# A change to a kernel

A Trainium2 kernel in Tile for eight cores. Each change is traced through the code before it is run; then its result is given, and at the end why.

## The inputs

From the reference program:

~~~python
kernel_name = 'mk_vit_tower_d1_tok_img1024_r4_ce68cd'
~~~

The reference program's inputs, by name, type and shape, before any split over the cores:

~~~text
x: bfloat16 [16, 256, 64, 2]
L0_tok_log_dt: bfloat16 [256]
L0_tok_inv_A_real: bfloat16 [256, 64]
L0_tok_A_imag: bfloat16 [256, 64]
L0_tok_B_ri: bfloat16 [256, 64, 2]
L0_attn_norm1_g: bfloat16 [256]
L0_attn_norm1_b: bfloat16 [256]
L0_attn_qkv_w: bfloat16 [768, 256]
L0_attn_proj_w: bfloat16 [256, 256]
L0_attn_proj_b: bfloat16 [256]
L0_attn_norm2_g: bfloat16 [256]
L0_attn_norm2_b: bfloat16 [256]
L0_attn_fc1_w: bfloat16 [1024, 256]
L0_attn_fc1_b: bfloat16 [1024]
L0_attn_fc2_w: bfloat16 [256, 1024]
L0_attn_fc2_b: bfloat16 [256]
L0_ffn_Wq: bfloat16 [256, 256]
L0_ffn_routers: bfloat16 [255, 256]
L0_ffn_leaf_keys: bfloat16 [256, 256]
L0_ffn_leaf_values: bfloat16 [256, 256]
L0_ffn_Wout_w: bfloat16 [256, 256]
L0_ffn_Wout_b: bfloat16 [256]
~~~

## The kernel

This version passes the check below. Lines that stand in the diff are not repeated here, as marked.

~~~python
import numpy as np
import ml_dtypes
from concourse import mybir
F32 = mybir.dt.float32
BF = mybir.dt.bfloat16
ACT = mybir.ActivationFunctionType
ALU = mybir.AluOpType
GROUPS = [list(range(8))]
def input_shard_spec():
    c = ("core_a", "core_b", "hbm")
    return {
        "x": (None, c, None, None),
        "L0_tok_log_dt": (c,),
        "L0_tok_inv_A_real": (c, None),
        "L0_tok_A_imag": (c, None),
        "L0_tok_B_ri": (c, None, None),
    }
def _rev(v, bits):
    r = 0
    for i in range(bits):
        r |= ((v >> i) & 1) << (bits - 1 - i)
    return r
CONST_COLS = {}
def _consts():
    parts = []
    n = 0
    def put(name, a):
        nonlocal n
        CONST_COLS[name] = (n, n + a.shape[1])
        n += a.shape[1]
        parts.append(a.astype(np.float32))
    eye = np.eye(128)
    put("ident", eye)
    put("avg", np.full((128, 128), 1 / 256))
    cen = np.eye(256) - 1 / 256
    put("cen0", cen[0:128])
    put("cen1", cen[128:256])
    idx = np.arange(128) // 16
    m = (idx[:, None] == idx[None, :]).astype(np.float32)
    put("mask", np.concatenate([m, m], 1))
    pn = np.zeros((256, 256))
    for k in range(8):
        for t in range(2**k):
            pn[2**k - 1 + t, 2**k + _rev(t, k)] = 1
    put("pn0", pn[0:128])
    put("pn1", pn[128:256])
    pl = np.zeros((256, 256))
    for t in range(256):
        pl[t, _rev(t, 8)] = 1
    put("pl0", pl[0:128])
    put("pl1", pl[128:256])
    return np.concatenate(parts, 1).astype(ml_dtypes.bfloat16)
def kernel(tc, ins, outs):
    nc = tc.nc
    V, S, G, T = nc.vector, nc.scalar, nc.gpsimd, nc.tensor
    out = outs[0]
    table = _consts()
    ctab = nc.inline_tensor(table, name="const_table")
    S.add_instruction(mybir.InstLoadActFuncSet(name=nc.get_next_instruction_name(), act_func_set_id=6, ins=[], outs=[]))
    with (
        tc.sbuf_pool(name="sb", bufs=1) as sb,
        tc.psum_pool(name="ps", bufs=1) as pp,
    ):
        uid = [0]
        def sbt(shape, dt=BF, name=None):
            uid[0] += 1
            return sb.tile(shape, dt, name=name or f"t{uid[0]}", tag=name or f"t{uid[0]}")
        def bank(dt=F32, shape=None, tag="a"):
            uid[0] += 1
            return pp.tile(shape or [128, 512], dt, name=f"p{uid[0]}", tag=tag, bufs={"a": 4, "dbl": 1, "acc": 2}[tag])
        x = ins["x"]
        xin = sbt([128, 4, 128], BF, "xin")
        ain = sbt([32, 2, 2, 64], BF, "ain")
        bin_ = sbt([32, 128], BF, "bin")
        dup = lambda a: a.unsqueeze(1).to_broadcast([a.shape[0], 2, 64])
        ldt = sbt([128, 32], BF, "ldt")
        cs = sbt([128, table.shape[1]], BF, "cs")
        ld = nc.sync.dma_start
        ld(out=ain[:, 0], in_=dup(ins["L0_tok_inv_A_real"][:, :]))
# ... lines 80 to 86 stand in the diff
            return cs[:, s + a : (e if b is None else s + b)]
        wq_n = sbt([128, 6, 256], BF, "wq_n")
        ld(out=wq_n[:], in_=ins["L0_attn_qkv_w"][:, :].rearrange("(t p) c -> p t c", p=128))
        e_mask = CONST_COLS["mask"][1]
        ld(out=cs[:, 128:e_mask], in_=ctab[:, 128:e_mask])
        wp_n = sbt([128, 2, 256], BF, "wp_n")
        ld(out=wp_n[:], in_=ins["L0_attn_proj_w"][:, :].rearrange("(t p) c -> p t c", p=128))
        w1_n = sbt([128, 8, 256], BF, "w1_n")
# ... lines 95 to 100 stand in the diff
        ld(out=cs[:, e_mask:], in_=ctab[:, e_mask:])
        fq_n = sbt([128, 2, 256], BF, "fq_n")
        ld(out=fq_n[:], in_=ins["L0_ffn_Wq"][:, :].rearrange("(t p) c -> p t c", p=128))
        lv_n = sbt([128, 2, 256], BF, "lv_n")
# ... lines 105 to 110 stand in the diff
            return t
        lnh = const([128, 1], float(np.log(0.5)))
        U = sbt([128, 3, 8, 32], F32, "U")
        R = sbt([128, 3, 10, 32], F32, "R")
        P = sbt([128, 3, 6, 32], F32, "P")
        for z in (U, R):
            G.memset(z[:, 0:3:2, 0, :], 0.0)
            G.memset(z[:, 1, 0, :], 1.0)
# ... lines 119 to 140 stand in the diff
        wq = sbt([128, 2, 768], BF, "wq")
        wp = sbt([128, 2, 256], BF, "wp")
        wpc = sbt([128, 2, 256], BF, "wpc")
        w1 = sbt([128, 2, 1024], BF, "w1")
        w2 = sbt([128, 8, 256], BF, "w2")
        gc = sbt([128, 2, 257], BF, "gc")
        vw = sbt([128, 2, 256], BF, "vw")
        rp = sbt([128, 2, 256], BF, "rp")
        lvp = sbt([128, 2, 256], BF, "lvp")
        wot = sbt([128, 2, 256], BF, "wot")
        graw = sbt([128, 2, 256], BF, "graw")
        vcol = sbt([128, 20], F32, "vcol")
        vcolb = sbt([128, 12], BF, "vcolb")
        hb = sbt([128, 2], F32, "hb")
        b1col = sbt([128, 8], F32, "b1col")
        col = lambda i, kc: vcol[:, 2 * i + kc : 2 * i + kc + 1]
        def transposes(dst, srcs):
            n = len(srcs)
            pt = bank(BF, [128, 8, 128])
            for i, s_ in enumerate(srcs):
                T.transpose(out=pt[:, i, :], in_=s_, identity=ident)
            evac(dst, pt[:, 0:n, :])
        def prep():
            for kc in range(2):
                transposes(wq[:, kc, :].rearrange("p (a b) -> p a b", a=6), [wq_n[:, i, 128 * kc : 128 * kc + 128] for i in range(6)])
                yield
            pv = bank(BF, [128, 20])
            T.transpose(out=pv[:], in_=vec[:], identity=ident[0:20, 0:20])
            S.copy(vcol[:], pv[:])
            S.copy(vcolb[:], pv[:, 0:12])
            yield
            transposes(wp[:].rearrange("p k (a b) -> p (k a) b", a=2), [wp_n[:, i, 128 * kc : 128 * kc + 128] for kc in range(2) for i in range(2)])
            yield
            pt = bank()
            for kc in range(2):
                for oc in range(2):
                    T.matmul(pt[:, 256 * kc : 256 * kc + 256], lhsT=wp_n[:, oc, 128 * kc : 128 * kc + 128], rhs=C(f"cen{oc}"), start=oc == 0, stop=oc == 1)
            evac(wpc[:].rearrange("p a b -> p (a b)"), pt[:])
            yield
            for kc in range(2):
                transposes(w1[:, kc, :].rearrange("p (a b) -> p a b", a=8), [w1_n[:, i, 128 * kc : 128 * kc + 128] for i in range(8)])
                yield
            for oc in range(2):
                transposes(w2[:, :, 128 * oc : 128 * oc + 128], [w2_n[:, oc, 128 * i : 128 * i + 128] for i in range(8)])
                yield
            pr = bank()
            for e in range(2):
                T.matmul(pr[:, 256 * e : 256 * e + 256], lhsT=rt_n[:, 0, 128 * e : 128 * e + 128], rhs=C("pn0"), start=True, stop=False)
                T.matmul(pr[:, 256 * e : 256 * e + 256], lhsT=rt_n[0:127, 1, 128 * e : 128 * e + 128], rhs=C("pn1")[0:127], start=False, stop=True)
            evac(rp[:].rearrange("p a b -> p (a b)"), pr[:])
            yield
            pr = bank()
            for d in range(2):
                for k in range(2):
                    T.matmul(pr[:, 256 * d : 256 * d + 256], lhsT=lv_n[:, k, 128 * d : 128 * d + 128], rhs=C(f"pl{k}"), start=k == 0, stop=k == 1)
            evac(lvp[:].rearrange("p a b -> p (a b)"), pr[:])
            yield
            transposes(wot[:].rearrange("p d (o b) -> p (d o) b", o=2), [wo_n[:, o, 128 * d : 128 * d + 128] for d in range(2) for o in range(2)])
            yield
            pr = bank()
            for c in range(2):
                for e in range(2):
                    T.matmul(pr[:, 256 * c : 256 * c + 256], lhsT=fq_n[:, e, 128 * c : 128 * c + 128], rhs=rp[:, e, :], start=e == 0, stop=e == 1)
            evac(graw[:].rearrange("p a b -> p (a b)"), pr[:])
            yield
            pr = bank()
            for l in range(2):
                for d in range(2):
                    T.matmul(pr[:, 256 * l : 256 * l + 256], lhsT=lvp[:, d, 128 * l : 128 * l + 128], rhs=wot[:, d, :], start=d == 0, stop=d == 1)
            S.mul(vw[:].rearrange("p a b -> p (a b)"), pr[:], 1 / 256)
            yield
            pr = bank()
            for c in range(2):
# ... lines 214 to 246 stand in the diff
        S.mul(R[:, 1:3, 8, :], pb2[:], 2.0)
        S.mul(R[:, 0, 8, :], pb2[:, 1, :], -2.0)
        S.mul(P[:, 1:3, 0, :], pb2[:], 2.0)
        S.mul(P[:, 0, 0, :], pb2[:, 1, :], -2.0)
        crd = sbt([128, 16, 32], BF, "crd")
        cid = sbt([128, 16, 32], BF, "cid")
        for q, dst in enumerate((crd, cid)):
            pc = bank(BF, [128, 4, 128])
            for t in range(4):
                T.transpose(out=pc[:, t, :], in_=xd[:, t, q].rearrange("p d n -> p (d n)"), identity=ident)
            S.copy(dst[:].rearrange("p c h -> p (c h)"), pc[:].rearrange("p t c -> p (t c)"))
        w = sbt([128, 2, 32], F32, "w")
        V.tensor_mul(w[:], ai[:], hdt[:].unsqueeze(1).to_broadcast([128, 2, 32]))
        wsq = sbt([128, 2, 32], F32, "wsq")
        V.tensor_mul(wsq[:], w[:], w[:])
        ssum = sbt([128, 32], F32, "ssum")
        V.scalar_tensor_tensor(out=ssum[:], in0=wsq[:, 0, :], scalar=1.0, in1=wsq[:, 1, :], op0=ALU.add, op1=ALU.add)
        den = sbt([128, 32], F32, "den")
        V.scalar_tensor_tensor(out=den[:], in0=w[:, 0, :], scalar=2.0, in1=ssum[:], op0=ALU.mult, op1=ALU.add)
        nr = sbt([128, 32], F32, "nr")
        V.tensor_scalar(nr[:], ssum[:], -1.0, 2.0, ALU.mult, ALU.add)
        rec = sbt([128, 32], F32, "rec")
        V.reciprocal(rec[:], den[:])
        def cmul(E, dst, d0, xt, x0, n, yt, y0):
            tmp = sbt([128, 2, n, 32], F32)
            tmp2 = sbt([128, 2, n, 32], F32)
            yr = yt[:, 1:2, y0 : y0 + 1, :].to_broadcast([128, 2, n, 32])
            yi = yt[:, 2:3, y0 : y0 + 1, :].to_broadcast([128, 2, n, 32])
            E.tensor_tensor(tmp[:], xt[:, 1:3, x0 : x0 + n, :], yr, ALU.mult)
            E.tensor_tensor(tmp2[:], xt[:, 0:2, x0 : x0 + n, :], yi, ALU.mult)
            E.tensor_tensor(dst[:, 1:3, d0 : d0 + n, :], tmp[:], tmp2[:], ALU.add)
            if E is V:
# ... lines 279 to 298 stand in the diff
        PR = sbt([128, 4, 32], BF, "PR")
# ... lines 300 to 360 stand in the diff
            sq = sbt([128, 2, 256], BF, f"sq{b}")
            S.activation(sq[:], xc[:], ACT.Square)
            yield
            var = bank(F32, [128, 256])
            for j in range(2):
                T.matmul(var[:], lhsT=C("avg"), rhs=sq[:, j, :], start=j == 0, stop=j == 1)
            lnv = sbt([128, 2, 256], F32, f"lnv{b}")
# ... lines 368 to 400 stand in the diff
                for t in range(2):
# ... lines 402 to 407 stand in the diff
            for hf in range(2):
# ... lines 409 to 426 stand in the diff
            var = bank(F32, [128, 256])
            for j in range(2):
                T.matmul(var[:], lhsT=C("avg"), rhs=sq[:, j, :], start=j == 0, stop=j == 1)
            lnv = sbt([128, 256], F32, f"lnb{b}")
# ... lines 431 to 474 stand in the diff
            V.tensor_scalar(st[:, 1, :], st[:, 0, :], -4.0, 4e-5, ALU.mult, ALU.add)
            G.tensor_tensor(st[:, 2, :], st[:, 1, :], mhalf[:, 0:2], ALU.pow)
            for t in range(2):
                S.activation(th[:, t, :], lg[:, t, 0:256], ACT.Tanh, scale=st[:, 2, t : t + 1])
            V.tensor_scalar(G2[:, :, 1, :], th[:], 1.0, None, ALU.add)
            V.tensor_scalar(G2[:, :, 0, :], th[:], -1.0, 1.0, ALU.mult, ALU.add)
            yield
            prev = G2[:, :, :, 1:2].rearrange("p t s n -> p t (s n)")
            for k in range(1, 8):
                n = 2**k
                nx = sbt([128, 2, 2, n], BF, f"lp{b}{k}")
                V.tensor_tensor(nx[:], prev.unsqueeze(2).to_broadcast([128, 2, 2, n]), G2[:, :, :, n : 2 * n], ALU.mult)
# ... lines 487 to 498 stand in the diff
                for lc in range(2):
                    T.matmul(po[:], lhsT=lpT[:, lc, :], rhs=vw[:, lc, :], start=False, stop=lc == 1)
                ob = sbt([128, 256], BF, f"ob{b}{t}")
                V.tensor_tensor(ob[:], po[:], wob[:], ALU.add)
                every = sbt([128, 8, 256], BF, f"every{b}{t}")
                with tc.collective(replica_groups=GROUPS, shared_outs=[every[:]], sems=1) as cc:
                    (sem,) = cc.sems
                    inc = cc.remote_dma_broadcast_einops(every[:], ob[:], remote_sem=sem, repeat="R p f -> S p R f")
# ... lines 507 to 516 stand in the diff
~~~

## The check

Each version is built for the chip and then run in the instruction-level simulator with its race detector on. The run must end, and the outputs must be finite and agree with the reference within bounds. A version can fail by a data race, a semaphore race, a deadlock, NaN or inf, wrong values, a read of memory that it has not written, or a refusal by the build. The simulator fills memory that was never written with NaN and refuses most reads of bytes that still belong to an earlier tile. Tile gives a tile its slot at its first write; tiles of one tag take their slots in the order in which the code first writes them, while other ready work may be reordered; a deadlock over slots is found when the kernel is built.

## Change 1, to the kernel above

~~~diff
--- before.py
+++ after.py
@@ -80,7 +80,7 @@
         nc.scalar.dma_start(out=ain[:, 1], in_=dup(ins["L0_tok_A_imag"][:, :]))
         ld(out=cs[:, 0:128], in_=ctab[:, 0:128])
         nc.scalar.dma_start(out=ldt[:], in_=ins["L0_tok_log_dt"][:].unsqueeze(0).to_broadcast([128, 32]))
-        G.dma_start(out=bin_[:], in_=ins["L0_tok_B_ri"][:, :, :].rearrange("h n r -> h (n r)"))
+        ld(out=bin_[:], in_=ins["L0_tok_B_ri"][:, :, :].rearrange("h n r -> h (n r)"))
         ld(out=xin[:], in_=x[:, :, :, :].rearrange("(t c) h n r -> (c h) t (n r)", t=4))
         def C(name, a=0, b=None):
             s, e = CONST_COLS[name]
@@ -95,6 +95,10 @@
         ld(out=w1_n[:], in_=ins["L0_attn_fc1_w"][:, :].rearrange("(t p) c -> p t c", p=128))
         w2_n = sbt([128, 2, 1024], BF, "w2_n")
         ld(out=w2_n[:], in_=ins["L0_attn_fc2_w"][:, :].rearrange("(t p) c -> p t c", p=128))
+        vec = sbt([20, 128], BF, "vec")
+        for i, nme in enumerate(("norm1_g", "norm1_b", "norm2_g", "norm2_b", "proj_b", "fc2_b")):
+            ld(out=vec[2 * i : 2 * i + 2, :], in_=ins["L0_attn_" + nme][:].rearrange("(a b) -> a b", a=2))
+        ld(out=vec[12:20, :], in_=ins["L0_attn_fc1_b"][:].rearrange("(a b) -> a b", a=8))
         rt_n = sbt([128, 2, 256], BF, "rt_n")
         ld(out=rt_n[:, 0, :], in_=ins["L0_ffn_routers"][0:128, :])
         ld(out=rt_n[0:127, 1, :], in_=ins["L0_ffn_routers"][128:255, :])
@@ -105,6 +109,8 @@
         ld(out=lv_n[:], in_=ins["L0_ffn_leaf_values"][:, :].rearrange("(t p) c -> p t c", p=128))
         wo_n = sbt([128, 2, 256], BF, "wo_n")
         ld(out=wo_n[:], in_=ins["L0_ffn_Wout_w"][:, :].rearrange("(t p) c -> p t c", p=128))
+        wob = sbt([128, 256], BF, "wob")
+        ld(out=wob[:], in_=ins["L0_ffn_Wout_b"][:].unsqueeze(0).to_broadcast([128, 256]))
         def const(shape, v, dt=F32):
             t = sbt(shape, dt)
             G.memset(t[:], v)
@@ -119,22 +125,14 @@
         bd = sbt([32, 2, 2, 64], BF, "bd")
         xd = sbt([128, 4, 2, 2, 64], BF, "xd")
         ri = lambda a: a.rearrange("p (n r) -> p r n", r=2).unsqueeze(2).to_broadcast([a.shape[0], 2, 2, 64])
-        G.tensor_copy(bd[:], ri(bin_[:]))
-        for t in range(4):
-            G.tensor_copy(xd[:, t], ri(xin[:, t, :]))
-        vec = sbt([20, 128], BF, "vec")
-        for i, nme in enumerate(("norm1_g", "norm1_b", "norm2_g", "norm2_b", "proj_b", "fc2_b")):
-            G.dma_start(out=vec[2 * i : 2 * i + 2, :], in_=ins["L0_attn_" + nme][:].rearrange("(a b) -> a b", a=2))
-        G.dma_start(out=vec[12:20, :], in_=ins["L0_attn_fc1_b"][:].rearrange("(a b) -> a b", a=8))
-        wob = sbt([128, 256], BF, "wob")
-        G.dma_start(out=wob[:], in_=ins["L0_ffn_Wout_b"][:].unsqueeze(0).to_broadcast([128, 256]))
         eps5 = const([128, 1], 1e-5)
         eps6 = const([128, 1], 1e-6)
         eps10 = const([128, 1], 1e-10)
+        neg1 = const([128, 1], -1.0)
         mhalf = const([128, 4], -0.5)
+        ones = const([128, 512], 1.0, BF)
         vaug = sbt([128, 2, 2, 2, 256], BF, "vaug")
-        for b in range(2):
-            G.memset(vaug[:, b, :, :, 128:256], 1.0)
+        zp = sbt([128, 1024], BF, "zp")
         ident = C("ident")
         def evac(dst, src):
             S.copy(dst, src)
@@ -214,33 +212,55 @@
                 for e in range(2):
                     T.matmul(pr[:, 256 * c : 256 * c + 256], lhsT=C(f"cen{e}", 128 * c, 128 * c + 128), rhs=graw[:, e, :], start=e == 0, stop=e == 1)
             evac(gc[:, :, 0:256], pr[:].rearrange("p (a b) -> p a b", a=2))
-            G.memset(gc[:, :, 256:257], 1 / 256)
             yield
         prep_it = prep()
         def do_prep(n):
             for _ in range(n):
                 next(prep_it, None)
-        pbc = sbt([128, 2], F32, "pbc")
+        rows = sbt([64, 1024], F32, "rows")
+        rhi = sbt([64, 1024], BF, "rhi")
+        def bias_rows():
+            two = lambda i, kc: vcolb[:, 2 * i + kc : 2 * i + kc + 1].to_broadcast([128, 128])
+            for a in (0, 512):
+                pr = bank()
+                n = 512 if a == 0 else 256
+                for kc in range(2):
+                    T.matmul(pr[:, 0:n], lhsT=two(1, kc), rhs=wq[:, kc, a : a + n], start=kc == 0, stop=kc == 1)
+                if a == 0:
+                    S.activation(rows[:, 0:512], pr[0:64, :], ACT.Identity, bias=one1[0:64])
+                else:
+                    for kc in range(2):
+                        T.matmul(pr[:, 256:512], lhsT=two(4, kc), rhs=C(f"cen{kc}"), start=kc == 0, stop=kc == 1)
+                    S.copy(rows[:, 512:1024], pr[0:64, :])
+            G.tensor_copy(zp[0:1, :], rows[0:1, :])
+            G.tensor_copy(rhi[32:33, :], rows[32:33, :])
+            G.tensor_sub(zp[32:33, :], rows[32:33, :], rhi[32:33, :])
+            G.tensor_add(hb[:], vcol[:, 8:10], vcol[:, 10:12])
+        one1 = const([128, 1], 1.0)
         def bias_cols():
             pr = bank()
             for m in range(8):
                 for kc in range(2):
                     T.matmul(pr[:, m : m + 1], lhsT=w1[:, kc, 128 * m : 128 * m + 128], rhs=vcolb[:, 6 + kc : 7 + kc], start=kc == 0, stop=kc == 1)
-            for j in range(2):
-                for i in range(2):
-                    T.matmul(pr[:, 8 + j : 9 + j], lhsT=C(f"cen{i}", 128 * j, 128 * j + 128), rhs=vcolb[:, 8 + i : 9 + i], start=i == 0, stop=i == 1)
-            V.tensor_add(b1col[:], pr[:, 0:8], vcol[:, 12:20])
-            V.tensor_copy(pbc[:], pr[:, 8:10])
-            V.tensor_add(hb[:], vcol[:, 8:10], vcol[:, 10:12])
-            V.tensor_sub(hb[:], hb[:], pbc[:])
+            S.copy(b1raw[:], pr[:, 0:8])
+            G.tensor_add(b1col[:], b1raw[:], vcol[:, 12:20])
+        b1raw = sbt([128, 8], F32, "b1raw")
+        EN = mybir.EngineType
+        man = tc.manual_schedule(engines={EN.PE, EN.Activation, EN.DVE, EN.Pool})
+        man.__enter__()
+        V.tensor_copy(bd[:], ri(bin_[:]))
+        for t in range(4):
+            G.tensor_copy(xd[:, t], ri(xin[:, t, :]))
+        G.memset(vaug[:, :, :, :, 128:256], 1.0)
+        G.memset(gc[:, :, 256:257], 1 / 256)
         pa = bank(BF, [128, 2, 32])
         for q in range(2):
             T.transpose(out=pa[:, q, :], in_=ain[:, q].rearrange("h d n -> h (d n)"), identity=ident[0:32, 0:32])
         hdt = sbt([128, 32], F32, "hdt")
         ai = sbt([128, 2, 32], F32, "ai")
-        S.activation(hdt[:], ldt[:], ACT.Exp, bias=lnh[:])
         S.activation(ai[:, 0, :], pa[:, 0, :], ACT.Exp)
         S.copy(ai[:, 1, :], pa[:, 1, :])
+        S.activation(hdt[:], ldt[:], ACT.Exp, bias=lnh[:])
         pb2 = bank(BF, [128, 2, 32])
         for q in range(2):
             T.transpose(out=pb2[:, q, :], in_=bd[:, q].rearrange("h d n -> h (d n)"), identity=ident[0:32, 0:32])
@@ -279,20 +299,6 @@
                 E.scalar_tensor_tensor(out=dst[:, 0, d0 : d0 + n, :], in0=tmp[:, 1], scalar=-1.0, in1=tmp2[:, 1], op0=ALU.mult, op1=ALU.subtract)
             else:
                 E.tensor_scalar(dst[:, 0, d0 : d0 + n, :], dst[:, 2, d0 : d0 + n, :], -1.0, None, ALU.mult)
-        with tc.manual_schedule(engines={mybir.EngineType.DVE}):
-            V.tensor_mul(U[:, 1, 1, :], nr[:], rec[:])
-            V.scalar_tensor_tensor(out=U[:, 2, 1, :], in0=w[:, 1, :], scalar=2.0, in1=rec[:], op0=ALU.mult, op1=ALU.mult)
-            V.scalar_tensor_tensor(out=U[:, 0, 1, :], in0=w[:, 1, :], scalar=-2.0, in1=rec[:], op0=ALU.mult, op1=ALU.mult)
-            cmul(V, U, 2, U, 1, 1, U, 1)
-            cmul(V, U, 3, U, 1, 2, U, 2)
-            cmul(G, U, 5, U, 1, 3, U, 4)
-            cmul(V, R, 1, U, 4, 1, U, 4)
-            cmul(V, R, 2, R, 1, 1, R, 1)
-            cmul(V, R, 3, R, 1, 2, R, 2)
-            cmul(V, R, 9, R, 4, 1, R, 4)
-            cmul(V, P, 1, R, 8, 2, R, 9)
-            cmul(V, R, 5, R, 1, 3, R, 4)
-            cmul(V, P, 3, P, 0, 2, P, 2)
         US = sbt([128, 8, 32], BF, "US")
         UT = sbt([128, 8, 32], BF, "UT")
         RR = sbt([128, 2, 8, 32], BF, "RR")
@@ -300,61 +306,91 @@
         PI = sbt([128, 4, 32], BF, "PI")
         pv4 = lambda lo, k: P[lo : lo + 64, k].rearrange("p (a b) h -> p a b h", b=3)[:, :, 0:2, :]
         v4 = lambda t, lo: t[lo : lo + 64].rearrange("p (a b) h -> p a b h", b=2)
+        V.tensor_mul(U[:, 1, 1, :], nr[:], rec[:])
+        V.scalar_tensor_tensor(out=U[:, 2, 1, :], in0=w[:, 1, :], scalar=2.0, in1=rec[:], op0=ALU.mult, op1=ALU.mult)
+        V.scalar_tensor_tensor(out=U[:, 0, 1, :], in0=w[:, 1, :], scalar=-2.0, in1=rec[:], op0=ALU.mult, op1=ALU.mult)
+        cmul(V, U, 2, U, 1, 1, U, 1)
+        cmul(V, U, 3, U, 1, 2, U, 2)
+        cmul(G, U, 5, U, 1, 3, U, 4)
+        cmul(V, R, 1, U, 4, 1, U, 4)
+        cmul(V, R, 2, R, 1, 1, R, 1)
+        cmul(V, R, 3, R, 1, 2, R, 2)
+        cmul(V, R, 9, R, 4, 1, R, 4)
+        cmul(V, R, 5, R, 1, 3, R, 4)
+        cmul(V, P, 1, R, 8, 2, R, 9)
+        cmul(V, P, 3, P, 0, 2, P, 2)
+        do_prep(3)
         S.copy(US[0:64], U[0:64, 1])
+        S.copy(UT[64:128], U[64:128, 1])
         S.copy(US[64:128], U[64:128, 2])
         S.copy(UT[0:64], U[0:64, 0])
-        S.copy(UT[64:128], U[64:128, 1])
+        do_prep(2)
         S.copy(RR[:], R[:, 1:3, 0:8, :])
+        do_prep(2)
         S.copy(v4(PI, 0), pv4(0, 0))
         S.mul(v4(PI, 64), pv4(64, 1), -1.0)
         S.copy(v4(PR, 0), pv4(0, 1))
         S.copy(v4(PR, 64), pv4(64, 0))
+        do_prep(100)
+        bias_rows()
+        bias_cols()
         snd = sbt([128, 8, 2, 2, 32], BF, "snd")
+        def warm(src, n):
+            d = bank(F32, [128, 512], tag="dbl")
+            for _ in range(n):
+                T.matmul(d[:], lhsT=ident, rhs=src, start=True, stop=True)
+        Qs, Q2s, Ws, W2s = [], [], [], []
+        for ch in range(2):
+            Ws.append(sbt([128, 4, 16, 16], BF, f"W{ch}"))
+            W2s.append(sbt([128, 4, 16, 16], BF, f"Wb{ch}"))
+            Qs.append(sbt([128, 8, 8, 16], BF, f"Q{ch}"))
+            Q2s.append(sbt([128, 8, 8, 16], BF, f"Qb{ch}"))
         pks = []
         for ch in range(2):
             hs = slice(16 * ch, 16 * ch + 16)
             full = [128, 8, 8, 16]
             wful = [128, 4, 16, 16]
-            W = sbt([128, 4, 16, 16], BF, f"W{ch}")
-            W2 = sbt([128, 4, 16, 16], BF, f"Wb{ch}")
-            Q = sbt([128, 8, 8, 16], BF, f"Q{ch}")
-            Q2 = sbt([128, 8, 8, 16], BF, f"Qb{ch}")
+            Q, Q2, W, W2 = Qs[ch], Q2s[ch], Ws[ch], W2s[ch]
             G.tensor_tensor(W2[:], cid[:, :, hs].unsqueeze(1).to_broadcast(wful), PI[:, :, hs].unsqueeze(2).to_broadcast(wful), ALU.mult)
-            with tc.manual_schedule(engines={mybir.EngineType.DVE}):
-                V.tensor_tensor(Q[:], US[:, :, hs].unsqueeze(1).to_broadcast(full), RR[:, 0, :, hs].unsqueeze(2).to_broadcast(full), ALU.mult)
-                V.tensor_tensor(Q2[:], UT[:, :, hs].unsqueeze(1).to_broadcast(full), RR[:, 1, :, hs].unsqueeze(2).to_broadcast(full), ALU.mult)
-                V.tensor_tensor(Q[:], Q[:], Q2[:], ALU.add)
-                V.tensor_tensor(W[:], crd[:, :, hs].unsqueeze(1).to_broadcast(wful), PR[:, :, hs].unsqueeze(2).to_broadcast(wful), ALU.mult)
-                V.tensor_tensor(W[:], W[:], W2[:], ALU.add)
+            V.tensor_tensor(Q2[:], UT[:, :, hs].unsqueeze(1).to_broadcast(full), RR[:, 1, :, hs].unsqueeze(2).to_broadcast(full), ALU.mult)
+            V.tensor_tensor(Q[:], US[:, :, hs].unsqueeze(1).to_broadcast(full), RR[:, 0, :, hs].unsqueeze(2).to_broadcast(full), ALU.mult)
+            V.tensor_tensor(Q[:], Q[:], Q2[:], ALU.add)
+            V.tensor_tensor(W[:], crd[:, :, hs].unsqueeze(1).to_broadcast(wful), PR[:, :, hs].unsqueeze(2).to_broadcast(wful), ALU.mult)
+            V.tensor_tensor(W[:], W[:], W2[:], ALU.add)
+            if ch == 0:
+                warm(Q2[:].rearrange("p a b h -> p (a b h)")[:, 0:512], 6)
             Qf = Q[:].rearrange("p a b h -> p (a b) h")
             pk = bank(F32, [128, 2, 2, 8, 16], tag="acc")
             Wg = W[:].rearrange("p (j g) (s b) h -> p g j b s h", g=2, b=2)
             for h in range(16):
                 for g in range(2):
-                    T.matmul(pk[64 * g : 64 * g + 64, :, :, :, h].rearrange("p j b s -> p (j b s)"), lhsT=Qf[:, :, h], rhs=W[:].rearrange("p (j g) (s b) h -> p g j s b h", g=2, b=2)[:, g, :, :, :, h], start=True, stop=True)
+                    T.matmul(pk[64 * g : 64 * g + 64, :, :, :, h].rearrange("p j b s -> p (j b s)"), lhsT=Qf[:, :, h], rhs=Wg[:, g, :, :, :, h], start=True, stop=True)
             pks.append(pk)
         for ch, pk in enumerate(pks):
-            pv = pk[:].rearrange("p j b s h -> p j (b s) h").rearrange("p j (s b) h -> p b s j h", b=2)
+            pv = pk[:].rearrange("p j b s h -> p j (b s) h").rearrange("p j (b s) h -> p b s j h", b=2)
             for b in range(2):
                 dst = snd[:, :, b, :, 16 * ch : 16 * ch + 16]
                 if b:
                     V.tensor_copy(dst, pv[:, b])
                 else:
                     S.copy(dst, pv[:, b])
+        man.__exit__(None, None, None)
         rcv = sbt([128, 8, 128], BF, "rcv")
         with tc.collective(replica_groups=GROUPS, shared_outs=[rcv[:]], sems=1) as cc:
             (sem,) = cc.sems
             inc = cc.remote_dma_broadcast_einops(rcv[:], snd[:].rearrange("p s b j h -> p s (b j h)"), remote_sem=sem, rearrange="R P S F -> S P R F")
             cc.wait_inc(sem, inc, acquire=[rcv[:]])
-        do_prep(100)
-        bias_cols()
-        def batch(b):
+        h2 = sbt([128, 2, 512], BF, "h2")
+        x1 = sbt([128, 2, 512], BF, "x1")
+        at = sbt([128, 2, 512], BF, "at")
+        hT = sbt([128, 2, 512], BF, "hT")
+        def attn(b):
             h0v = lambda j: rcv[:].rearrange("p r (b j h) -> p b j r h", b=2, j=2)[:, b, j]
+            bs = slice(256 * b, 256 * b + 256)
             hn = sbt([128, 2, 256], BF, f"hn{b}")
-            x1 = sbt([128, 2, 256], BF, f"x1{b}")
             qT = sbt([128, 2, 256], BF, f"qT{b}")
             ksb = sbt([128, 2, 256], BF, f"ksb{b}")
-            xc = bank(F32, [128, 2, 256])
+            xc = bank(F32, [128, 2, 256], tag="acc")
             for j in range(2):
                 for i in range(2):
                     T.matmul(xc[:, j, :], lhsT=C(f"cen{i}", 128 * j, 128 * j + 128), rhs=h0v(i), start=i == 0, stop=i == 1)
@@ -368,33 +404,27 @@
             rs = sbt([128, 2, 256], F32, f"rs{b}")
             S.activation(lnv[:, 0, :], var[:], ACT.Ln, bias=eps10[:], scale=1.0 + 1e-5)
             S.activation(rs[:, 0, :], lnv[:, 0, :], ACT.Exp, scale=-0.5)
-            S.activation(lnv[:, 1, :], var[:], ACT.Ln, bias=eps5[:])
             for j in range(2):
                 V.scalar_tensor_tensor(out=hn[:, j, :], in0=xc[:, j, :], scalar=col(0, j), in1=rs[:, 0, :], op0=ALU.mult, op1=ALU.mult)
-            for j in range(2):
-                V.tensor_scalar(hn[:, j, :], hn[:, j, :], col(1, j), None, ALU.add)
-            S.activation(rs[:, 1, :], lnv[:, 1, :], ACT.Exp, scale=-0.5)
-            V.tensor_tensor(x1[:], xc[:], rs[:, 1:2, :].to_broadcast([128, 2, 256]), ALU.mult)
-            for j in range(2):
-                V.tensor_scalar(x1[:, j, :], x1[:, j, :], pbc[:, j : j + 1], None, ALU.add)
             yield
             pkv = bank(F32, [128, 2, 512], tag="dbl")
             for t in range(2):
-                for kc in range(2):
-                    T.matmul(pkv[:, t, :], lhsT=hn[:, kc, 128 * t : 128 * t + 128], rhs=wq[:, kc, 256:768], start=kc == 0, stop=kc == 1)
+                T.matmul(pkv[:, t, :], lhsT=ones[:, 0:128], rhs=zp[:, 256:768], start=True, stop=False)
+            for t in range(2):
+                for kc in range(2):
+                    T.matmul(pkv[:, t, :], lhsT=hn[:, kc, 128 * t : 128 * t + 128], rhs=wq[:, kc, 256:768], start=False, stop=kc == 1)
             ek = sbt([128, 2, 256], BF, f"ek{b}")
-            S.activation(ek[:], pkv[:, :, 0:256], ACT.Exp)
-            V.tensor_scalar(ek[:], ek[:], 1.0, None, ALU.min)
-            V.scalar_tensor_tensor(out=ksb[:], in0=pkv[:, :, 0:256], scalar=0.0, in1=ek[:], op0=ALU.max, op1=ALU.add)
+            S.activation(ek[:], pkv[:, :, 0:256], ACT.Exp, bias=neg1[:])
+            V.scalar_tensor_tensor(out=ksb[:], in0=ek[:], scalar=1.0, in1=pkv[:, :, 0:256], op0=ALU.min, op1=ALU.max)
             S.copy(vaug[:, b, :, :, 0:128], pkv[:, :, 256:512].rearrange("p t (a c) -> p t a c", a=2))
             pq = bank(F32, [128, 2, 256])
             for oc in range(2):
-                for kc in range(2):
-                    T.matmul(pq[:, oc, :], lhsT=wq[:, kc, 128 * oc : 128 * oc + 128], rhs=hn[:, kc, :], start=kc == 0, stop=kc == 1)
+                T.matmul(pq[:, oc, :], lhsT=zp[:, 128 * oc : 128 * oc + 128], rhs=ones[:, 0:256], start=True, stop=False)
+                for kc in range(2):
+                    T.matmul(pq[:, oc, :], lhsT=wq[:, kc, 128 * oc : 128 * oc + 128], rhs=hn[:, kc, :], start=False, stop=kc == 1)
             eq = sbt([128, 2, 256], BF, f"eq{b}")
-            S.activation(eq[:], pq[:], ACT.Exp)
-            V.tensor_scalar(eq[:], eq[:], 1.0, None, ALU.min)
-            V.scalar_tensor_tensor(out=qT[:], in0=pq[:], scalar=0.0, in1=eq[:], op0=ALU.max, op1=ALU.add)
+            S.activation(eq[:], pq[:], ACT.Exp, bias=neg1[:])
+            V.scalar_tensor_tensor(out=qT[:], in0=eq[:], scalar=1.0, in1=pq[:], op0=ALU.min, op1=ALU.max)
             yield
             pkv = bank(F32, [128, 2, 256])
             for hf in range(2):
@@ -402,6 +432,8 @@
                     T.matmul(pkv[:, hf, :], lhsT=ksb[:, t, 128 * hf : 128 * hf + 128], rhs=vaug[:, b, t, hf, :], start=t == 0, stop=t == 1)
             kvm = sbt([128, 2, 256], BF, f"kvm{b}")
             V.tensor_tensor(kvm[:], pkv[:], C("mask").unsqueeze(1).to_broadcast([128, 2, 256]), ALU.mult)
+            S.activation(lnv[:, 1, :], var[:], ACT.Ln, bias=eps5[:])
+            S.activation(rs[:, 1, :], lnv[:, 1, :], ACT.Exp, scale=-0.5)
             yield
             num = bank(F32, [128, 2, 256])
             dn = bank(F32, [128, 2, 256])
@@ -409,18 +441,20 @@
                 T.matmul(dn[:, hf, :], lhsT=kvm[:, hf, 128:256], rhs=qT[:, hf, :], start=True, stop=True)
             for hf in range(2):
                 T.matmul(num[:, hf, :], lhsT=kvm[:, hf, 0:128], rhs=qT[:, hf, :], start=True, stop=True)
+            V.tensor_tensor(x1[:, :, bs], xc[:], rs[:, 1:2, :].to_broadcast([128, 2, 256]), ALU.mult)
             zl = sbt([128, 2, 256], F32, f"zl{b}")
             zr = sbt([128, 2, 256], F32, f"zr{b}")
             S.activation(zl[:], dn[:], ACT.Ln, bias=eps6[:])
             S.activation(zr[:], zl[:], ACT.Exp, scale=-1.0)
-            at = sbt([128, 2, 256], BF, f"at{b}")
-            V.tensor_tensor(at[:], num[:], zr[:], ALU.mult)
+            V.tensor_tensor(at[:, :, bs], num[:], zr[:], ALU.mult)
             yield
             x2 = bank(F32, [128, 2, 256])
             for o in range(2):
-                T.matmul(x2[:, o, :], lhsT=ident, rhs=x1[:, o, :], start=True, stop=False)
-                for kc in range(2):
-                    T.matmul(x2[:, o, :], lhsT=wpc[:, kc, 128 * o : 128 * o + 128], rhs=at[:, kc, :], start=False, stop=kc == 1)
+                T.matmul(x2[:, o, :], lhsT=zp[:, 768 + 128 * o : 896 + 128 * o], rhs=ones[:, 0:256], start=o == 0, stop=False)
+                T.matmul(x2[:, o, :], lhsT=ident, rhs=x1[:, o, bs], start=False, stop=False)
+            for o in range(2):
+                for kc in range(2):
+                    T.matmul(x2[:, o, :], lhsT=wpc[:, kc, 128 * o : 128 * o + 128], rhs=at[:, kc, bs], start=False, stop=kc == 1 and o == 1)
             sq = sbt([128, 2, 256], BF, f"sqb{b}")
             S.activation(sq[:], x2[:], ACT.Square)
             yield
@@ -431,44 +465,47 @@
             rs = sbt([128, 256], F32, f"rsb{b}")
             S.activation(lnv[:], var[:], ACT.Ln, bias=eps5[:])
             S.activation(rs[:], lnv[:], ACT.Exp, scale=-0.5)
-            h2 = sbt([128, 2, 256], BF, f"h2{b}")
             for j in range(2):
-                V.scalar_tensor_tensor(out=h2[:, j, :], in0=x2[:, j, :], scalar=col(2, j), in1=rs[:], op0=ALU.mult, op1=ALU.mult)
-            yield "gelu"
-            ha = bank(F32, [128, 2, 256], tag="acc")
-            hT = sbt([128, 2, 256], BF, f"hT{b}")
-            gt = sbt([128, 8, 256], BF, f"gt{b}")
+                V.scalar_tensor_tensor(out=h2[:, j, bs], in0=x2[:, j, :], scalar=col(2, j), in1=rs[:], op0=ALU.mult, op1=ALU.mult)
+            yield
+        def mlp():
+            ha = [bank(F32, [128, 512], tag="acc") for _ in range(2)]
+            gt = sbt([128, 8, 512], BF, "gt")
             for o in range(2):
-                T.matmul(ha[:, o, :], lhsT=ident, rhs=h0v(o), start=o == 0, stop=False)
-                T.matmul(ha[:, o, :], lhsT=ident, rhs=x1[:, o, :], start=False, stop=False)
-                for kc in range(2):
-                    T.matmul(ha[:, o, :], lhsT=wp[:, kc, 128 * o : 128 * o + 128], rhs=at[:, kc, :], start=False, stop=False)
-            for m in range(0, 8, 2):
-                pf = bank(F32, [128, 2, 256])
-                for i in range(2):
-                    for kc in range(2):
-                        T.matmul(pf[:, i, :], lhsT=w1[:, kc, 128 * (m + i) : 128 * (m + i) + 128], rhs=h2[:, kc, :], start=kc == 0, stop=kc == 1)
-                for i in range(2):
-                    S.activation(gt[:, m + i, :], pf[:, i, :], ACT.Gelu, bias=b1col[:, m + i : m + i + 1])
-            yield
+                T.matmul(ha[o][:], lhsT=ident, rhs=x1[:, o, :], start=True, stop=False)
+                for b in range(2):
+                    T.matmul(ha[o][:, 256 * b : 256 * b + 256], lhsT=ident, rhs=rcv[:].rearrange("p r (b j h) -> p b j r h", b=2, j=2)[:, b, o], start=False, stop=False)
+                for kc in range(2):
+                    T.matmul(ha[o][:], lhsT=wp[:, kc, 128 * o : 128 * o + 128], rhs=at[:, kc, :], start=False, stop=False)
+            def fc2(m):
+                for o in range(2):
+                    T.matmul(ha[o][:], lhsT=w2[:, m, 128 * o : 128 * o + 128], rhs=gt[:, m, :], start=False, stop=m == 7)
             for m in range(8):
-                for o in range(2):
-                    T.matmul(ha[:, o, :], lhsT=w2[:, m, 128 * o : 128 * o + 128], rhs=gt[:, m, :], start=False, stop=m == 7 and o == 1)
-            for o in range(2):
-                V.tensor_scalar(hT[:, o, :], ha[:, o, :], hb[:, o : o + 1], None, ALU.add)
+                pf = bank(F32, [128, 512])
+                for kc in range(2):
+                    T.matmul(pf[:], lhsT=w1[:, kc, 128 * m : 128 * m + 128], rhs=h2[:, kc, :], start=kc == 0, stop=kc == 1)
+                S.activation(gt[:, m, :], pf[:], ACT.Gelu, bias=b1col[:, m : m + 1])
+                if m >= 3:
+                    fc2(m - 3)
+            for m in range(5, 8):
+                fc2(m)
+            S.activation(hT[:, 0, :], ha[0][:], ACT.Identity, bias=hb[:, 0:1])
+            V.tensor_scalar(hT[:, 1, :], ha[1][:], hb[:, 1:2], None, ALU.add)
+        def ffn(b):
+            bs = slice(256 * b, 256 * b + 256)
             sq3 = sbt([128, 2, 256], BF, f"sq3{b}")
-            V.tensor_tensor(sq3[:], hT[:], hT[:], ALU.mult)
-            yield
+            V.tensor_tensor(sq3[:], hT[:, :, bs], hT[:, :, bs], ALU.mult)
             G2 = sbt([128, 2, 2, 256], BF, f"G2{b}")
             th = sbt([128, 2, 256], F32, f"th{b}")
             st = sbt([128, 4, 2], F32, f"st{b}")
             lg = bank(F32, [128, 2, 512], tag="dbl")
             for t in range(2):
-                ts_ = slice(128 * t, 128 * t + 128)
-                for j in range(2):
-                    T.matmul(lg[:, t, 258:259], lhsT=sq3[:, j, ts_], rhs=gc[:, j, 256:257], start=j == 0, stop=j == 1)
+                ts_ = slice(256 * b + 128 * t, 256 * b + 128 * t + 128)
                 for j in range(2):
                     T.matmul(lg[:, t, 0:257], lhsT=hT[:, j, ts_], rhs=gc[:, j, :], start=j == 0, stop=j == 1)
+            for t in range(2):
+                for j in range(2):
+                    T.matmul(lg[:, t, 258:259], lhsT=sq3[:, j, 128 * t : 128 * t + 128], rhs=gc[:, j, 256:257], start=j == 0, stop=j == 1)
             V.tensor_copy(st[:, 3, :], lg[:, :, 256])
             V.tensor_tensor(st[:, 0, :], st[:, 3, :], st[:, 3, :], ALU.mult)
             V.tensor_tensor(st[:, 0, :], st[:, 0, :], lg[:, :, 258], ALU.subtract)
@@ -487,12 +524,12 @@
                 prev = nx[:].rearrange("p t s n -> p t (s n)")
             yield
             for t in range(2):
-                ts_ = slice(128 * t, 128 * t + 128)
+                ts_ = slice(256 * b + 128 * t, 256 * b + 128 * t + 128)
                 pt = bank(BF, [128, 2, 128])
                 for lc in range(2):
                     T.transpose(out=pt[:, lc, :], in_=prev[:, t, 128 * lc : 128 * lc + 128], identity=ident)
                 lpT = sbt([128, 2, 128], BF, f"lpT{b}{t}")
-                V.tensor_copy(lpT[:], pt[:])
+                S.copy(lpT[:], pt[:])
                 po = bank(F32, [128, 256])
                 for j in range(2):
                     T.matmul(po[:, 128 * j : 128 * j + 128], lhsT=hT[:, j, ts_], rhs=ident, start=j == 0, stop=False)
@@ -507,10 +544,13 @@
                     cc.wait_inc(sem, inc, acquire=[every[:]])
                 nc.sync.dma_start(out=out[:, :, :].rearrange("(r b) (t p) l -> b t p r l", b=2, t=2)[b, t], in_=every[:])
                 yield
-        g0, g1 = batch(0), batch(1)
-        with tc.manual_schedule(engines={mybir.EngineType.Activation}):
+        def lockstep(g0, g1):
             live = True
             while live:
                 a = next(g0, "end")
                 c = next(g1, "end")
                 live = not (a == "end" and c == "end")
+        with tc.manual_schedule(engines={EN.Activation}):
+            lockstep(attn(0), attn(1))
+            mlp()
+            lockstep(ffn(0), ffn(1))
~~~

### Trace

1. Hunks in order.
   - `bin_` moves from a `G.dma_start` to a sync DMA.
   - `vec` and `wob` loads move to sync; shapes stay [20,128] and [128,256].
   - Setup adds `neg1`, `ones` [128,512] BF and `zp` [128,1024] BF. It drops the `vaug` memset loop and the Pool copies into `bd` and `xd`.
   - `gc` memset leaves `prep`. `pbc` goes; `rows`, `rhi`, `bias_rows`, `one1` and `b1raw` arrive. A manual schedule over PE, Activation, DVE and Pool opens; `bd`, `xd`, `vaug` and `gc` are written inside it.
   - The `cmul` chain moves below US/UT/RR; `do_prep`, `bias_rows`, `bias_cols` and `warm` (tag "dbl") are interleaved. The W and Q tiles are allocated earlier. The `pk` column order becomes j, b, s.
   - `batch` splits into `attn`, `mlp` and `ffn`. `xc` takes tag "acc". Bias matmuls read `zp` and `ones`. `h2`, `x1`, `at` and `hT` cover both batches.
   - `lpT` evacuates on ScalarE, and a lockstep driver replaces the old loop.

2. Moved loads. `vec[:]` is read by the PE transpose in `prep`. Its seven DMAs fill rows 0-1, 2-3, up to 10-11, then 12-20, so all 20 rows are written. `wob` is filled whole, and `bin_` is a plain copy that any queue may issue. DMA completion is not ordered by queue, but Tile makes the reader wait on every writer. These close.

3. Moved initialisers. `G.memset(vaug[:, :, :, :, 128:256], 1.0)` covers the same bytes as the old two-trip loop, and columns 0:128 come from the `S.copy` in `attn`. `gc[:, :, 256:257]` is still memset, and `prep` fills 0:256. `bd` is written by `V.tensor_copy`, and `xd` by four Pool copies before the transposes read it. `hb` and `b1col` are both written in full by Pool from SBUF operands.

4. Who writes `rows`, `rhi` and `zp`? In `bias_rows`, trip a=0 writes `rows[:, 0:512]` from `pr[0:64, :]`, which two K-steps filled over 512 columns. Trip a=512 fills `pr[:, 0:256]`, then `pr[:, 256:512]` with the centred projection bias, and copies to `rows[:, 512:1024]`. So `rows` is complete on 64 partitions. `rhi[32:33, :]` is written just before `tensor_sub` reads that same row. PSUM is read by ScalarE, and Pool touches SBUF only, which is legal.

5. `zp` has two writers: `G.tensor_copy(zp[0:1, :], rows[0:1, :])` and `G.tensor_sub(zp[32:33, :], rows[32:33, :], rhi[32:33, :])`. That is 2 partitions of 128, the high part and the residual of one bias row. The other 126 partitions ought to be zero for the scheme to work. Is there a fill? The name is new, so every line that uses it must be an added line. After `zp = sbt([128, 1024], BF, "zp")` come `ident` and `evac`. The memsets added later address `vaug` and `gc`, and `const` memsets only its own tiles. No added line writes partitions 1-31 or 33-127.

6. Do the readers touch those partitions? First is `T.matmul(pkv[:, t, :], lhsT=ones[:, 0:128], rhs=zp[:, 256:768], start=True, stop=False)`. The moving operand is `zp[:, ...]`, partitions 0-127, so K=128. For t=0 each output is the sum over 128 partitions of 1.0 times zp. Only partitions 0 and 32 hold values; 126 terms are never-written bytes, which the simulator fills with NaN. Next, `lhsT=zp[:, 128 * oc : 128 * oc + 128]` in `pq` and `zp[:, 768 + 128 * o : 896 + 128 * o]` in `x2` read all 128 partitions too. The tag "zp" has one slot of its own, so no earlier tile leaves zeros there. The semaphores order the two Pool writes before the matmul, but they do not make the other rows written. This holds on every schedule and every core.

7. Remaining PSUM accumulation. In `x2`, `start=o == 0` clears the whole 2 KiB bank's bits; the o=1 bias matmul then finds clear bits and overwrites, as the Trainium skill's PSUM page describes. `pkv` puts t=0 and t=1 in separate banks of 512 fp32. In `pq`, oc=1 starts only after the three matmuls of oc=0, so clearing bits costs nothing.

8. Bank budget: "a" 4, "dbl" 1 slot of two banks, "acc" 2, total 8. In `attn`, `xc` of both batches holds both "acc" slots, and its last reader is the `x1` multiply in stage four; `mlp` takes them after that. In stage three `var0`, `var1` and two `pkv` are four "a" slots. If `pkv0` waits for `var0`, the `Ln` that frees it does not depend on `pkv0`, and it precedes no Activation work that frees it. No cycle shows.

9. Algebra. `rows[:, 0:512]` gets +1, so the PSUM value is x+1 and `neg1` restores exp(x). max(min(exp x, 1), x+1) equals the old max(x, 0)+min(exp x, 1), since exp x ≥ 1+x. `x1` no longer carries `pbc`, and `hb` no longer subtracts it, so these agree. The new `pk` order b,s matches `(b s)` in `pv`.

10. Weighing: the one fault found is certain. The first `pkv` matmul reads 126 partitions of `zp` that nothing wrote. NaN downstream is its consequence, so the read itself is the class met first; a report worded as NaN is the near alternative. The forecast is a failure through a read of unwritten memory.

Verdict before the run: it reads memory that it has not written, or goes out of bounds (chance of passing: 3 in 100).

### Result

The version read memory that it had not written, or went out of bounds.

~~~text
concourse.bass_interp.WorkerFailure: Worker process crashed during simulation: 1 (exit code 1), 2 (exit code 1), 3 (exit code 1), 4 (exit code 1), 5 (exit code 1), 6 (exit code 1), 7 (exit code 1), 8 (exit code 1)
Worker 1 raised RuntimeError: Attempt to read data for sbuf tensor zp_165 (id: 34) accessed memory that's partially uninitialized
(The other workers' errors are in this exception's `raised`, and on stderr.)
~~~

## Trying a fix

Steps 5 and 6 found it: `zp_165` is the tile `zp`, 128 partitions with only 0 and 32 written, and eight workers crashed alike on a partly uninitialized read. Zeros are needed first; a Vector memset also puts a cross-engine wait before both Pool writes.

~~~diff
--- before.py
+++ after.py
@@ -134,4 +134,5 @@
         vaug = sbt([128, 2, 2, 2, 256], BF, "vaug")
         zp = sbt([128, 1024], BF, "zp")
+        V.memset(zp[:], 0.0)
         ident = C("ident")
         def evac(dst, src):
~~~

All 128 partitions of `zp` become zero before Pool writes rows 0 and 32, so the `ones` matmuls add only the high part and the residual. The memset needs no slot and waits on nothing, and it precedes the manual schedule. `rhi` is read only in its written row. The first fault could hide a numerical or race fault in the rewritten attention, but its algebra, accumulation flags and bank counts hold when recounted, so a pass is likely. Chance of passing: 87 in 100.

The patched version passed the check.

The run confirms that the zero fill closes the read and that nothing else in change 1 failed this check; it was not run on a chip. The patch cures the fault and gives up no part of the change, at the cost of one Vector memset. "Crashed alike" goes too far: only Worker 1's error is printed, the rest show exit code 1. "Needs no slot" is false: as the first write, the memset takes the slot of `zp`, though no extra one.

## Why change 1 failed

The deciding rule is the stated check on never-written memory: a plain matmul's read of it is refused. A matmul sums over every partition that its operands name, so writing the two rows that carry data is not enough.

Before the change no matmul read such a tile: `hn` got its bias from `col(1, j)` and `x1` from `pbc`, per-partition columns written in full.

The result on a chip would be unreliable (not run): leftover SBUF bytes in 126 rows would be added to q, k, v and x2, and no line makes them zero.

The trace in hindsight. The forecast was right; step 5 decided it by finding two writers and no fill, and step 6 added the readers.

Step 2 is false in "then 12-20": `vec[12:20, :]` fills rows 12 to 19, which still makes 20 rows.

Step 8 holds if the stages of `attn` are counted from zero: the `x1` multiply follows four yields and the one-bank `pkv` follows three. Its conclusion, that no slot cycle shows, fits the runs, since the failing version already reached simulation. The patched version shows that the moved loads, bias algebra and bank budget together met this check.

To carry over. When a change packs data into a few partitions of a new tile that a matmul reads over all 128, find the line that fills the remaining partitions before the first read.
